# A change to a kernel

A Trainium2 kernel in raw Bass. Each change is traced through the code before it is run; then its result is given, and at the end why.

## The inputs

The reference program's inputs, by name, type and shape:

~~~text
x: float32 [4096, 128]
adj: float32 [4096, 4096]
L0_gnn_kernel: float32 [128, 128]
L0_gnn_bias: float32 [128]
L0_gnn_beta: float32 [4096]
L1_gnn_H_v: float32 [128, 1]
L2_gnn_W: float32 [128, 256]
L2_gnn_b: float32 [128]
L3_gnn_Wq: float32 [128, 128]
L3_gnn_bq: float32 [128]
L3_gnn_Wk: float32 [128, 128]
L3_gnn_bk: float32 [128]
L3_gnn_Wv: float32 [128, 128]
L3_gnn_bv: float32 [128]
L3_gnn_Ws: float32 [128, 128]
L3_gnn_bs: float32 [128]
L3_gnn_Wb: float32 [384, 1]
~~~

## The kernel

This version passes the check below. Parts that the changes do not touch are left out, as marked.

~~~python
from contextlib import ExitStack
import numpy as np
import concourse.bass as bass
from concourse import mybir
F32 = mybir.dt.float32
BF16 = mybir.dt.bfloat16
F16 = mybir.dt.float16
I32 = mybir.dt.int32
ALU = mybir.AluOpType
ACT = mybir.ActivationFunctionType
AX = mybir.AxisListType
P = 128
N = 4096
T = N // P
NB = 8
BW = N // NB
TB = BW // P
NQ = 4
MQ = T // NQ
SEEN = 2 * NQ
H = 4
C = P // H
NC = N // P
QC = 4
QW = QC * P
HALF = QC // 2
NP = N // QW
QUADS = T * NP
NBUF = 6
NBUF2 = 4
STEPS = -(-QUADS // NBUF)
BEHIND = 2 * (NBUF - 1)
FLAT = QUADS + 2 * NBUF
ZERO_ROW = NB * P * T * TB
DB = 3
DT = DB * TB
FIXED = (T - DT) // NBUF2 - 1
# ... lines 38 to 48 left out
def build(nc, x, adj_rows, k0, b0, beta, hv, w2, b2, wq, bq, wkvs, bkvs, wb, out, h1_table, h2_table, kv_table,
          adj_table, mask_table):
    ctx = ExitStack()
    with ctx:
        def sb(name, shape, dt=F32):
            return ctx.enter_context(nc.sbuf_tensor(name, shape, dt))
        def sem(name):
            return ctx.enter_context(nc.semaphore(name))
# ... lines 57 to 65 left out
        zeros = sb("zeros", [P, P])
# ... lines 67 to 77 left out
        h_t = sb("h_t", [P, TB, P + 1])
# ... lines 79 to 100 left out
        stage = sb("stage", [P, NBUF, QC], I32)
        adj_stage = sb("adj_stage", [P, 2, QC], I32)
        node_flat = sb("node_flat", [P, FLAT * QC], I32)
        posi = sb("posi", [P, TB, T], I32)
        sloti = sb("sloti", [P, TB, T], I32)
# ... lines 106 to 112 left out
        ends = sb("ends", [P, T + 1])
        bounds = sb("bounds", [P, T + 1], I32)
# ... lines 115 to 117 left out
        stepsi = sb("stepsi", [P, 2], I32)
# ... lines 119 to 124 left out
        quad_tile = sb("quad_tile", [P, 3 * P], I32)
        quad_first = sb("quad_first", [P, 3 * P])
        cap = sb("cap", [P, 3 * P])
# ... lines 128 to 133 stand in the diff
        half_sum = work[:, 16384:18432].rearrange("p (m n) -> p m n", m=MQ // 2)
        quarter_sum = work[:, 18432:19456].rearrange("p (m n) -> p m n", m=MQ // 4)
        hbeta = work[:, 19456:19968].rearrange("p (t f) -> p t f", t=TB)
        upd = work[:, 22528:23040].rearrange("p (t f) -> p t f", t=TB)
        inv = work[:, 23040:23044]
        ag = work[:, 29568:30592].rearrange("p (h c n) -> p h c n", h=4, c=HALF)
# ... lines 140 to 142 left out
        ac = work[:, 0:3072].rearrange("p (b c n) -> p b c n", b=NBUF, c=QC)
        hg1 = work[:, 3072:6168].rearrange("p (b c f) -> p b c f", b=NBUF, c=QC)
        hg2 = work[:, 2048:4096].rearrange("p (b c f) -> p b c f", b=NBUF2, c=QC)
        kvg = work[:, 0:6144].rearrange("p (b c f) -> p b c f", b=NBUF, c=QC)
        neg = work[:, 6168:6680]
        lgT = work[:, 6680:7704].rearrange("p (b c n) -> p b c n", b=2, c=QC)
        e = work[:, 8704:12800].rearrange("p (b h m) -> p b h m", b=2, h=H)
        e1 = e[:, :, 0, :]
        eT = work[:, 12800:14848].rearrange("p (c h n) -> p c h n", c=QC, h=H)
        kT = work[:, 14848:15360]
        ring2 = work[:, 4112:4112 + 4 * 4096].rearrange("p (q m n) -> p q m n", q=NQ, m=MQ)
# ... lines 154 to 174 left out
        slot_seen = sem("slot_seen")
# ... lines 176 to 181 left out
        list_read = sem("list_read")
        link_i = sem("link_i")
        link_t = sem("link_t")
        link_l = sem("link_l")
# ... lines 186 to 192 stand in the diff
        first_staged = sem("first_staged")
        staged2 = sem("staged2")
        ag_full = [sem(f"ag_full{h}") for h in range(4)]
        ag_stored = [sem(f"ag_stored{h}") for h in range(4)]
# ... lines 197 to 199 left out
        row_stored = [sem(f"row_stored{b}") for b in range(TB)]
# ... lines 201 to 247 left out
        post_done = {k: sem(f"post_done{k}") for k in (1, 2, 3)}
# ... lines 249 to 251 left out
        slot_full = [sem(f"slot_full{q}") for q in range(NQ)]
        slot_used = [sem(f"slot_used{q}") for q in range(NQ)]
        slot_summed = [sem(f"slot_summed{q}") for q in range(NQ)]
        agg_done = sem("agg_done")
# ... lines 256 to 259 left out
        primed = [flag_ready, flag_ready, slot_seen, agg_out, up_used, up_done, deg_done, place_read,
                  list_read, list_read, list_done, list_done, kT_done, kT_out, s_done, s_read,
# ... lines 262 to 273 left out
        def wait(eng, s, value):
            if isinstance(value, int) and value <= 0:
                return
            eng.wait_ge(s, value)
        def settle(eng):
            eng.nop(nofuse=True)
        def each_tile(eng, body, n=T):
            for b in range(TB):
                body(b, b)
            with eng.Fori(1, n // TB) as i:
                for b in range(TB):
                    body(TB * i + b, b)
        def overlapped(eng, head, tail, lead=1, n=T):
            for t in range(lead):
                head(t, t)
            for b in range(TB):
                head(b + lead, (b + lead) % TB)
                tail(b, b)
            with eng.Fori(1, n // TB - 1) as i:
                for b in range(TB):
                    head(TB * i + b + lead, (b + lead) % TB)
                    tail(TB * i + b, b)
            for b in range(TB):
                if b + lead < TB:
                    head(n - TB + b + lead, b + lead)
                tail(n - TB + b, b)
        def rows_stored(eng, k, t, b):
            wait(eng, row_stored[b], 4 * T * (k - 1) + 4 * (t - b))
        def wide_row(v):
            return v.rearrange("p (a f) -> p a f", a=1).to_broadcast([P, FT, P])
# ... lines 304 to 309 left out
        def turns_of(eng):
            return eng.value_load(stepsi[0:1, 0:1], min_val=1, max_val=STEPS)
        def each_quad(eng, body, last=None):
            last = turns_of(eng) if last is None else last
            with eng.Fori(0, last) as i:
                for b in range(NBUF):
                    body(Quad(i, b))
            return last
        def sparse_quads(eng, body, beside=None, between=None):
# ... lines 319 to 325 left out
            last = eng.value_load(stepsi[0:1, 1:2], min_val=FIXED + 1, max_val=MOST2)
            with eng.Fori(FIXED, last) as i:
                for b in range(NBUF2):
                    body(Quad(i, b, NBUF2))
            return last
        def first_sparse(eng):
            return eng.value_load(bounds[0:1, DT:DT + 1], min_val=DT, max_val=DT * NP)
# ... lines 333 to 337 left out
        def adj_loaded(eng, k, g, turns=None):
            parts = {1: 2, 2: 1, 3: 3}[k]
            copied = 16 if k != 2 and g.b < NBUF - 1 else 0
            done = 32 * loads_of_layer_1(g, turns) - copied if k == 3 else 0
            eng.wait_ge(ac_full[k][g.b], 16 * parts * (g.turn + 1) - copied + done)
# ... lines 343 to 348 stand in the diff
            def __init__(self, dve, s, per, turn=0):
                self.dve, self.s, self.per, self.base, self.n = dve, s, per, per * turn, 0
            def __call__(self, ins):
                self.n += 1
                assert self.n <= self.per
                ins.then_inc(self.s, 1)
                self.dve.wait_ge(self.s, self.base + self.n)
                settle(self.dve)
            def end(self):
                assert self.n == self.per, self.n
        def adj_block(nb, q):
            return adj_rows[bass.ds(nb * (P * T * TB), P * T * TB), :].rearrange(
                "(p m t) n -> p m (t n)", p=P, m=T)[:, q * MQ:(q + 1) * MQ, :]
        @block.sync
        def _(sp):
            block_rows = adj_block
# ... lines 365 to 367 left out
            for q in range(2):
                sp.dma_start(ring[:, q, :, :], block_rows(0, q)).then_inc(slot_full[q], 16)
            for dst, src in ((k0_sb[:, :], k0), (w2_sb[:, :, :], w2.rearrange("(a f) o -> f a o", a=2)),
                             (hv_bc[:, :], hv.rearrange("f a -> a f").to_broadcast([P, P])),
                             (beta_sb[:, :], beta.rearrange("(t p) -> p t", p=P)),
                             (wq_sb[:, :], wq), (bq_sb[:, :], bq.rearrange("(p a) -> p a", a=1)),
                             (b0_bc[:, :], b0.rearrange("(a f) -> a f", a=1).to_broadcast([P, P])),
                             (b2_bc[:, :], b2.rearrange("(a f) -> a f", a=1).to_broadcast([P, P])),
                             (wb_bc[:, :], wb.rearrange("f a -> a f").to_broadcast([P, 3 * P]))):
                with nc.allow_non_contiguous_dma(reason="small constants"):
                    sp.dma_start(dst, src).then_inc(ld, 16)
            for j, (w, b) in enumerate(zip(wkvs, bkvs)):
                sp.dma_start(wkvs_sb[:, j * P:(j + 1) * P], w).then_inc(ld, 16)
                sp.dma_start(bkvs_bc[:, j * P:(j + 1) * P],
# ... lines 382 to 402 stand in the diff
                        sp.wait_ge(ready, TB * i + b + 1)
                        rows = table[0:N, :].rearrange("(p m) f -> p m f", p=P)[:, bass.ds(TB * i + b, 1), :]
                        got = h_sb[:, TB * i + b, :] if k == 2 else row[:, b, :]
                        sp.dma_start(rows.rearrange("p m f -> p (m f)"), got).then_inc(row_stored[b], 16)
            def adj_read(eng, k, q):
                if k == 3:
                    eng.wait_ge(s_read, H * q + 1)
                else:
                    s, n = {1: (lgT_ready, 1), 2: (pv_done[2], 2)}[k]
                    eng.wait_ge(s, q + n)
            def load_adj(k):
                begin = first_sparse(sp) if k == 2 else 0
                bufs = BUFS[k]
                def load_index(g):
                    sp.dma_start(stage[:, g.b, :], node_flat[:, bass.ds(QC * g.q, QC)]).then_inc(ac_full[k][g.b], 16)
                def load(g):
                    q, b = g.q + begin, g.b
                    if k == 3:
                        t = quad_value(sp, quad_tile, q, T)
                        sp.dma_start(mk[:, b, :], mask_table[bass.ds(q * P, P), :]).then_inc(ac_full[k][b], 16)
                        sp.dma_start(qs[:, b, :], qT[:, bass.ds(t * P, P)]).then_inc(ac_full[k][b], 16)
                        return
                    sp.dma_start(ac[:, b, :, :], adj_table[bass.ds(q * P + P, P), :]
                                 .rearrange("p (c n) -> p c n", c=QC)).then_inc(ac_full[k][b], 16)
                def store_mask(g):
                    sp.wait_ge(mk_ready, g.q + 3)
                    settle(sp)
                    sp.dma_start(mask_table[bass.ds(g.q * P, P), :], mk[:, g.b, :]).then_inc(mk_stored[g.b], 16)
                def mask_stored(g):
                    sp.wait_ge(mk_stored[g.b], 16 * (g.turn + 1))
                    settle(sp)
                    sp.sem_inc(mk_free, 1)
# ... lines 435 to 445 left out
                if k == 1:
                    end = Quad(steps, 0)
                    sp.wait_ge(mk_ready, end.q + 3)
                    for n in range(NBUF - 1):
                        sp.dma_start(mask_table[bass.ds((end.q + n) * P, P), :], mk[:, 0, :]).then_inc(mk_all, 16)
                    sp.wait_ge(mk_all, 16 * (NBUF - 1))
                    settle(sp)
                for b in range(bufs - 1):
# ... lines 454 to 469 stand in the diff
                nodes_gathered(sp, 1, Quad(turns1, b))
            for q in range(NQ):
                sp.dma_start(ring2[:, q, :, :], block_rows(0, q)).then_inc(slot_full[q], 16)
            store_rows(2)
            load_adj(2)
            store_rows(3)
            sp.wait_ge(post_done[3], T + 1)
# ... lines 477 to 484 left out
        def _(pool):
            for s in primed:
                pool.sem_inc(s, 1)
            nc.gpsimd.iota(iota_s[:, :, :], [[1, P], [0, T]], 0, 0, True).then_inc(iotas, 1)
            nc.gpsimd.iota(iota_r[:, :], [[1, T]], -N // 2, T, True).then_inc(iotas, 1)
            nc.gpsimd.iota(iota_n[:, :], [[P, NC]], 0, 1, True).then_inc(iotas, 1)
            nc.gpsimd.iota(iota_j[:, :, :], [[0, TB], [QW, NP]], 0, 0, True).then_inc(iotas, 1)
            nc.gpsimd.iota(row0[:, :], [[P * T * TB, NB], [1, TB]], -ZERO_ROW, 0, True).then_inc(iotas, 1)
# ... lines 493 to 504 left out
            nc.gpsimd.memset(zeros[:, :], 0.0).then_inc(cst, 1)
            nc.gpsimd.memset(half_neg[:, :], 0.5 * NEG).then_inc(cst, 1)
            pool.wait_ge(cst, 4)
            nc.gpsimd.affine_select(out=ident[:, :], in_=ident[:, :], compare_op=ALU.not_equal, fill=1.0,
                                    base=0, pattern=[[-1, P]], channel_multiplier=1).then_inc(cst, 1)
            nc.gpsimd.memset(node_flat[:, :], N).then_inc(padded, 1)
# ... lines 511 to 550 stand in the diff
                first = pool.value_load(pairs[0:1, bass.ds(n, 1)], min_val=0, max_val=QUADS // 2)
                end = pool.value_load(pairs[0:1, bass.ds(n + 1, 1)], min_val=1, max_val=QUADS // 2)
# ... lines 553 to 567 stand in the diff
                bufs = BUFS[k]
                firsts = {1: NBUF - 1, 2: NBUF2, 3: NBUF - 1}
                def place_index(g):
                    nc.gpsimd.tensor_copy(stage[:, g.b, :], node_flat[:, bass.ds(QC * (g.q + begin), QC)]).then_inc(first_staged, 1)
                def gather(g):
# ... lines 573 to 575 left out
                    elif k == 2:
# ... lines 577 to 579 left out
                    settle(pool)
                    for c in range(QC):
                        nc.gpsimd.indirect_dma_start(
                            out=rows[:, b, c, :], out_offset=None, in_=table,
                            in_offset=bass.IndirectOffsetOnAxis(ap=stage[:, b, c:c + 1], axis=0)).then_inc(hg_full[k][b], 16)
# ... lines 585 to 591 left out
                for b in range(TB):
                    pool.wait_ge(row_stored[b], 4 * T * k)
                for b in range(bufs - 1):
                    gather(Quad(0, b, bufs))
                steps = sparse_quads(pool, step) if k == 2 else each_quad(pool, step, turns)
                for b in range(bufs - 1):
                    nodes_gathered(pool, k, Quad(steps, b, bufs), turns)
                    settle(pool)
# ... lines 600 to 606 stand in the diff
            nc.gpsimd.memset(acc3, 0.0).then_inc(state_reset[3], 1)
            gather_nodes(3)
        @block.scalar
        def _(act):
            def normalise(k):
# ... lines 612 to 614 left out
                def relu(t, b):
# ... lines 616 to 620 left out
                    to = h_sb[:, t, :] if k == 0 else h_t[:, b, 0:P]
                    nc.scalar.activation(to, x_sb[:, t, :], ACT.Relu, bias=nmean[:, bass.ds(t, 1)],
                                         scale=rstd[:, bass.ds(t, 1)]).then_inc(ht_ready[k], 1)
# ... lines 624 to 626 left out
                    nc.scalar.activation(hT[:, b % 2, :], ps[:, b % 2, 0:P], ACT.Copy).then_inc(hT_ready, 1)
                    if k == 3 and not (isinstance(t, int) and t == 0):
                        queries(t - 1, (b - 1) % TB)
                def queries(t, b):
# ... lines 631 to 638 stand in the diff
                    queries(T - 1, (T - 1) % TB)
            def dense_out(nb):
                act.wait_ge(agg_done, NB + nb + 1)
                act.wait_ge(dense_turned, nb)
                nc.scalar.activation(aggT2, ps[:, 4 + nb, :], ACT.Copy).then_inc(agg_out, 1)
            def use_exp():
                nc.scalar.activation(tiny[:, 0:1], ones[:, 0:1], ACT.Exp)
# ... lines 646 to 654 stand in the diff
                ins.then_inc(hbeta_ready, 1)
                act.wait_ge(flag_ready, nb + 1)
                for q in range(NQ):
                    act.wait_ge(slot_full[q], 16 * nb + 16)
                    for half in range(2):
                        act.wait_ge(slot_seen, SEEN * nb + 2 * q + half + 1)
                        settle(act)
                        for m in range(MQ // 2 * half, MQ // 2 * (half + 1)):
                            for t in range(TB):
                                ins = nc.scalar.activation(unread[:, m % (MQ // 2) * TB + t, :],
# ... lines 665 to 674 stand in the diff
                act.wait_ge(mx_ready[1], q + 2)
                act.wait_ge(eT_done[1], q + 1)
                act.wait_ge(pv_read[1], q + 1)
# ... lines 678 to 684 left out
            def turned1(g):
                act.wait_ge(eT_done[1], g.q + 2)
                act.wait_ge(pv_done[1], g.q + 2)
                nc.scalar.activation(eT[:, :, 0, :], ps[:, 3, :].rearrange("p (c n) -> p c n", c=QC),
# ... lines 689 to 699 left out
            for s in range(NQ, DB * NQ):
                nb, q = s // NQ, s % NQ
                act.wait_ge(slot_used[q] if q < NQ - 1 else agg_done, NB + nb)
                settle(act)
                act.dma_start(ring2[:, q, :, :], adj_block(nb, q)).then_inc(slot_full[q], 16)
                if q == NQ - 1:
# ... lines 706 to 726 left out
            def turned3(g, c):
                act.wait_ge(eT_done[3], QC * g.q + c + 2)
# ... lines 729 to 767 left out
        def _(dve):
# ... lines 769 to 772 left out
            def moments(k, count):
                if count is not None:
                    dve.wait_ge(stat_done[k], count)
                link = Link(dve, link_ln, 8, k)
# ... lines 777 to 789 left out
                link.end()
                nc.vector.tensor_copy(lnw[:, 0, :], nmean[:, :]).then_inc(ln_ready, 1)
            def node_terms(k):
                def score(t, b):
                    dve.wait_ge(ht_ready[1], t + 1)
                    wait(dve, post_done[1], t)
                    nc.vector.tensor_tensor_reduce(out=junk, in0=h_t[:, b, 0:P], in1=hv_bc[:, :], scale=1.0,
                                                   scalar=0.0, op0=ALU.mult, op1=ALU.add,
                                                   accum_out=h_t[:, b, P:P + 1]).then_inc(post_done[1], 1)
                def products(t, b):
# ... lines 800 to 810 left out
                    ins.then_inc(post_done[k], 1)
# ... lines 812 to 814 left out
            def mark(nb):
                dve.wait_ge(slot_seen, SEEN * nb + SEEN + 1)
                nc.vector.tensor_scalar(flag[:, :, :], seen_of(nb)[:, :, :], 0.0, None, ALU.not_equal).then_inc(flag_ready, 1)
            def place(nb):
# ... lines 819 to 843 left out
                link(nc.vector.tensor_scalar(pairs[:, bass.ds(2 * nb + 1, 2)], bounds[:, bass.ds(nb * TB + 2, TB // 2, step=2)], 1,
                                             None, ALU.logical_shift_right))
                link.end()
            def code(nb, j):
# ... lines 848 to 850 left out
                nc.vector.tensor_tensor(coded[:, b, 1, :, :], iota_c, chunk[:, j:j + 1, :]
                                        .to_broadcast([P, NC, T]), ALU.is_equal).then_inc(link_t, 1)
                nc.vector.tensor_tensor(onehot[:, b, :, :], iota_s[:, :, :], slot[:, j:j + 1, :]
                                        .to_broadcast([P, P, T]), ALU.is_equal)
                dve.wait_ge(link_t, n + 1)
                nc.vector.tensor_tensor(coded[:, b, 0, :, :], coded[:, b, 1, :, :], iota_r[:, :]
                                        .rearrange("p (a m) -> p a m", a=1).to_broadcast([P, NC, T]), ALU.mult).then_inc(coded_ready, 1)
# ... lines 858 to 860 left out
            def lists(nb, j):
                n = nb * TB + j
                link = Link(dve, link_l, 1, n)
                begin = dve.value_load(bounds[0:1, bass.ds(n, 1)], min_val=0, max_val=QUADS - NP)
                place = bass.ds(QC * begin, NC)
                dve.wait_ge(list_read, n + 2)
                dve.wait_ge(fold_done, n + 1)
                settle(dve)
                got, there = ps[:, 7 if j % 2 else 3, P:P + NC], present[:, j, :]
                nc.vector.scalar_tensor_tensor(idxf[:, 0, :], got, -0.5 * N, there, ALU.add, ALU.mult)
                link(nc.vector.scalar_tensor_tensor(idxf[:, 1, :], got, row0[:, bass.ds(n, 1)], there, ALU.add, ALU.mult))
                nc.vector.tensor_scalar(node_flat[:, place], idxf[:, 0, :], float(N), None, ALU.add)
                nc.vector.tensor_scalar(adj_flat[:, place], idxf[:, 1, :], float(TB), float(ZERO_ROW), ALU.mult,
                                        ALU.add).then_inc(list_read, 1)
                link.end()
            def number_quads():
                link = Link(dve, link_q, 12)
                ends_in = ends[:, 1:T + 1].rearrange("p (a t) -> p a t", a=1).to_broadcast([P, 3, T])
                nums = qnum[:, :].rearrange("p (c a) -> p c a", a=1).to_broadcast([P, 3, T])
# ... lines 880 to 885 left out
                first = begin
                link(nc.vector.tensor_tensor(first, qnum[:, :], begin, ALU.is_equal))
                for n, (v, table) in enumerate(((tile, quad_tile), (first, quad_first))):
# ... lines 889 to 894 left out
                    link(nc.vector.tensor_copy(table[:, :], ps[:, 1, 0:3 * P]))
                link(nc.vector.tensor_scalar(cap[:, :], quad_first[:, :], LOW - HIGH, HIGH, ALU.mult, ALU.add))
                link(nc.vector.tensor_tensor(sparse[:, :], ends[:, T:T + 1], ends[:, DT:DT + 1], ALU.subtract))
                nc.vector.tensor_scalar(below[:, :], step_at2[:, :], sparse[:, 0:1], None, ALU.is_lt)
                link(nc.vector.tensor_scalar(step_at[:, :], step_at[:, :], ends[:, T:T + 1], None, ALU.is_lt))
                nc.vector.tensor_reduce(steps[:, 0:1], step_at[:, :], AX.X, ALU.add)
                link(nc.vector.tensor_reduce(steps[:, 1:2], below[:, :], AX.X, ALU.add))
                link.end()
                nc.vector.tensor_copy(stepsi[:, :], steps[:, :]).then_inc(tables_ready, 1)
                dve.wait_ge(tables_ready, 1)
            def reduce_slot(nb, q):
                dve.wait_ge(slot_full[q], 16 * nb + 16 if not isinstance(nb, int) else 16 * (nb + 1))
                link = Link(dve, link_sum, 2, nb * NQ + q)
                link(nc.vector.tensor_tensor(half_sum, ring[:, q, 0:MQ // 2, :], ring[:, q, MQ // 2:MQ, :], ALU.add))
                link(nc.vector.tensor_tensor(quarter_sum, half_sum[:, 0:MQ // 4, :], half_sum[:, MQ // 4:MQ // 2, :], ALU.add))
                link.end()
                if q == 0:
                    dve.wait_ge(deg_done, nb + 1)
                nc.vector.tensor_tensor(degp[:, q, :], quarter_sum[:, 0, :], quarter_sum[:, 1, :],
                                        ALU.add).then_inc(slot_summed[q], 1)
            def update(nb):
                link = Link(dve, link_up, 3, nb)
                xs = x_sb[:, bass.ds(nb * TB, TB), :]
                got = ps[:, 1, :].rearrange("p (t f) -> p t f", t=TB)
                dve.wait_ge(deg_done, nb + 2)
                link(nc.vector.tensor_tensor(inv, ps[:, 6, 0:TB], beta_sb[:, bass.ds(nb * TB, TB)], ALU.add))
# ... lines 921 to 927 left out
                link(nc.vector.tensor_tensor(xs, upd, b0_bc[:, :].rearrange("p (a f) -> p a f", a=1)
                                             .to_broadcast([P, TB, P]), ALU.add))
                link.end()
                row_stats(1, nb)
            def block0(nb, last):
                for q in range(NQ):
                    reduce_slot(nb, q)
                    if last is not None:
                        if q == 0:
                            place(last)
                        else:
                            list_quarters(last, q - 1)
                        code(last, q)
                        if q == 0:
                            update(last)
                        if q > 1:
                            lists(last, q - 2)
                dve.wait_ge(agg_done, nb + 1)
                nc.vector.tensor_copy(aggT[:, :], ps[:, 0, :]).then_inc(agg_out, 1)
                mark(nb)
                if last is not None:
                    list_quarters(last, TB - 1)
                    lists(last, TB - 2)
                    lists(last, TB - 1)
            for i in range(2):
                dve.wait_ge(x_full[i], 16)
                for n in range(NB // 2):
                    row_stats(0, NB // 2 * i + n)
            moments(0, NB)
# ... lines 957 to 959 left out
            dve.wait_ge(padded, 3)
            link = Link(dve, link_s, 2)
# ... lines 962 to 964 left out
            link(nc.vector.tensor_scalar(row0[:, :], row0[:, :], 0.5 * N * TB, 1.0 / TB, ALU.add, ALU.mult))
            link.end()
            nc.vector.memset(ends[:, 0:1], 0.0)
            nc.vector.memset(pairs[:, 0:1], 0.0)
            nc.vector.memset(bounds[:, 0:1], 0.0).then_inc(bounds_ready, 1)
            dve.wait_ge(bounds_ready, 1)
            block0(0, None)
# ... lines 972 to 977 stand in the diff
            list_quarters(NB - 1, 0)
            code(NB - 1, 2)
            list_quarters(NB - 1, 1)
            lists(NB - 1, 0)
            code(NB - 1, 3)
            list_quarters(NB - 1, 2)
            lists(NB - 1, 1)
            list_quarters(NB - 1, 3)
            lists(NB - 1, 2)
            lists(NB - 1, 3)
            moments(1, NB)
# ... lines 989 to 992 left out
            def logits(g):
# ... lines 994 to 998 left out
                link = Link(dve, link_a, 1, q)
                link(nc.vector.tensor_scalar(neg, ac[:, b, :, :].rearrange("p c n -> p (c n)"), 0.0, NEG,
                                             ALU.is_equal, ALU.mult))
                link.end()
                for c in range(QC):
# ... lines 1004 to 1006 left out
            def maxima(g):
                q, b = g.q, g.b
                old = best[:, (b - 1) % NBUF:(b - 1) % NBUF + 1]
                capped = cap[:, bass.ds(q, 1)]
                dve.wait_ge(lg_done, q + 2)
                link = Link(dve, link_m, 2, q)
                link(nc.vector.tensor_reduce(want, ps[:, b % 2, :], AX.X, ALU.max))
                link(nc.vector.scalar_tensor_tensor(best[:, b:b + 1], old, capped, want, ALU.min, ALU.max))
                link.end()
                nc.vector.scalar_tensor_tensor(grown[:, b:b + 1], old, capped, best[:, b:b + 1], ALU.min, ALU.subtract)
                nc.vector.tensor_scalar(nbest[:, b:b + 1], best[:, b:b + 1], -1.0, None, ALU.mult).then_inc(mx_ready[1], 1)
            def add_up(g):
                q, b = g.q, g.b
                t = quad_value(dve, quad_tile, q, T)
                total = totals[:, bass.ds(t, 1), :].rearrange("p t a -> p (t a)")
                dve.wait_ge(al_ready[1], q + 2)
                dve.wait_ge(e_ready[1], q + 3)
                settle(dve)
                nc.vector.scalar_tensor_tensor(total, total, alpha[:, b:b + 1], part[:, b:b + 1], ALU.mult, ALU.add)
                dve.wait_ge(pv_done[1], q + 3)
                settle(dve)
# ... lines 1028 to 1030 left out
                settle(dve)
            def finish1():
                link = Link(dve, link_e[1], 1 + GROUPS)
# ... lines 1034 to 1044 left out
                link.end()
# ... lines 1046 to 1050 left out
            nc.vector.tensor_scalar(hmean, ps[:, 6, 0:P], 1.0 / N, None, ALU.mult).then_inc(post_done[1], 1)
            dve.wait_ge(post_done[1], T + 1)
            nc.vector.memset(sm[:, 3:3 + NBUF], 0.0)
            nc.vector.memset(totals[:, :, :], 1.0)
            nc.vector.tensor_copy(acc, hmean.rearrange("p (a f) -> p a f", a=1)
                                  .to_broadcast([P, T + 1, P])).then_inc(state_reset[1], 1)
# ... lines 1057 to 1060 left out
            end = Quad(each_quad(dve, step1), 0)
            dve.wait_ge(e_ready[1], end.q + 3)
            settle(dve)
# ... lines 1064 to 1067 left out
            def step2(g):
# ... lines 1069 to 1072 left out
                settle(dve)
                nc.vector.tensor_copy(stage[:, b, :], node_flat[:, bass.ds(QC * (ahead.q + begin2), QC)]).then_inc(staged2, 1)
                dve.wait_ge(pv_done[2], q + 3)
                settle(dve)
                nc.vector.tensor_tensor(acc[:, t, :], acc[:, t, :], ps[:, b, 0:P], ALU.add).then_inc(pv_read[2], 1)
                dve.wait_ge(pv_read[2], q + 3)
                settle(dve)
            link = Link(dve, link_w, 1)
            nc.vector.tensor_tensor(wb_bc[:, 0:P], wb_bc[:, 0:P], wb_bc[:, 2 * P:3 * P], ALU.add)
            link(nc.vector.tensor_tensor(wb_bc[:, P:2 * P], wb_bc[:, P:2 * P], wb_bc[:, 2 * P:3 * P], ALU.subtract))
            link.end()
            for n, rows in enumerate((wkvs_sb, bkvs_bc)):
                ins = nc.vector.tensor_tensor_reduce(out=junks[:, n, :], in0=rows[:, 2 * P:3 * P], in1=wb_bc[:, P:2 * P], scale=1.0,
                                                     scalar=0.0, op0=ALU.mult, op1=ALU.add,
                                                     accum_out=rows[:, 3 * P:3 * P + 1])
# ... lines 1088 to 1091 left out
            def add_block(nb):
                rows = acc[:, TB * nb:TB * nb + TB, :]
                dve.wait_ge(dense_turned, nb + 1)
                settle(dve)
                nc.vector.tensor_tensor(rows, rows, ps[:, 7, :].rearrange("p (t f) -> p t f", t=TB),
# ... lines 1097 to 1118 left out
            def scores(g):
                q, b = g.q, g.b
                if not isinstance(q, int):
                    dve.wait_ge(eT_done[3], QC * q - QC + 1)
# ... lines 1123 to 1138 left out
            def turned3(g, c):
                dve.wait_ge(eT_done[3], QC * g.q + c + 2)
# ... lines 1141 to 1214 left out
            nc.vector.memset(qT[:, T * P:(T + 1) * P], 0.0).then_inc(post_done[3], 1)
            dve.wait_ge(post_done[3], T)
# ... lines 1217 to 1224 left out
            end = Quad(each_quad(dve, step3, turns3), 0)
            dve.wait_ge(e_ready[3], H * end.q + H + 3)
# ... lines 1227 to 1229 left out
        def _(pe):
# ... lines 1231 to 1233 left out
            def project(k):
# ... lines 1235 to 1238 left out
                def turn(t, b):
                    pe.wait_ge(ht_ready[k], t + 1)
                    wait(pe, hT_ready, T * (k - 2) + t - 1)
                    nc.tensor.transpose(ps[:, b % 2, 0:P], h_t[:, b, 0:P], ident[:, :]).then_inc(tr_done, 1)
                def multiply(t, b):
                    pe.wait_ge(hT_ready, T * (k - 2) + t + 1)
                    wait(pe, post_done[k], t - 1)
                    rows, bank = hT[:, b % 2, :], 2 + b % 2
# ... lines 1247 to 1264 left out
            def a_list(nb, j):
                n = nb * TB + j
                pe.wait_ge(coded_ready, n + 1)
                pe.wait_ge(list_read, n + 1)
# ... lines 1269 to 1276 left out
            def block0(nb, last):
# ... lines 1278 to 1280 left out
                for q in range(NQ):
                    pe.wait_ge(slot_full[q], 16 * (nb + 1))
# ... lines 1283 to 1287 left out
                    if q < NQ - 1:
                        ins.then_inc(slot_used[q], 1)
                    else:
# ... lines 1291 to 1293 left out
                        ins.then_inc(agg_done, 1)
# ... lines 1295 to 1299 left out
                for q in range(NQ):
                    pe.wait_ge(slot_summed[q], nb + 1)
# ... lines 1302 to 1327 left out
            mm(ps[:, 6, 0:P], zeros[:, :], ident[:, :], start=False, stop=True).then_inc(mean_done, 1)
# ... lines 1329 to 1359 left out
            pe.wait_ge(post_done[2], T)
# ... lines 1361 to 1368 left out
            def dense(u):
                nb, m = u // T, u % T
                q = m // MQ
                if m % MQ == 0:
                    pe.wait_ge(slot_full[q], 16 * (NB + nb + 1))
                ins = mm(ps[:, 4 + nb, :], h_sb[:, m, :], ring2[:, q, m % MQ, :], start=(m == 0), stop=(m == T - 1))
                if m == T - 1:
                    ins.then_inc(agg_done, 1)
                elif m % MQ == MQ - 1:
                    ins.then_inc(slot_used[q], 1)
            def turn_block(nb):
                pe.wait_ge(agg_out, NB + nb + 2)
# ... lines 1381 to 1394 left out
            pe.wait_ge(post_done[3], T)
# ... lines 1396 to 1402 left out
            def scores(g):
# ... lines 1404 to 1407 left out
                for h in range(H):
                    rows = slice(C * h, C * h + C)
                    mm(ps[:, 1 + h, :], qs[rows, b, :], kT[rows, :], start=True, stop=True).then_inc(s_done, 1)
# ... lines 1411 to 1446 left out
def kernel(**inputs):
# ... lines 1448 to 1464 left out
    h1_table, h2_table, kv_table, adj_table = (
# ... lines 1466 to 1473 left out
~~~

## The check

Each version is built for the chip and then run in the instruction-level simulator with its race detector on. The run must end, and the outputs must be finite and agree with the reference within bounds. A version can fail by a data race, a semaphore race, a deadlock, NaN or inf, wrong values, a read of memory that it has not written, or a refusal by the build. The simulator fills memory that was never written with NaN and refuses most reads of bytes that still belong to an earlier tile. The race detector takes semaphore waits and drains, with what follows from them, as order. Queue order serves between TensorE's matmuls and transposes, except in the row-tile case below; on another engine it does not order a compute instruction's write after an earlier compute instruction's read, whatever the distance. It also counts as data races, when nothing orders them, two engines on one PSUM bank and 32-partition quadrant, reads included; two matmuls from different row tiles of one tiling mode into one bank and quadrant; and two Pool instructions in which different Q7 cores both read or both write the same 16 partitions, the cores being counted from each operand's start partition. A wait on an engine's compute instruction covers its earlier compute instructions. Most reads of SBUF or PSUM bytes last written under another tensor's name are refused, padding included.

## Change 1, to the kernel above

~~~diff
--- before.py
+++ after.py
@@ -128,6 +128,7 @@
         idxf = sb("idxf", [P, 2, NC])
         adj_flat = sb("adj_flat", [P, FLAT * QC], I32)
         pairs = sb("pairs", [P, 2 * NB + 1], I32)
+        last_pair = sb("last_pair", [P, 1], I32)
         ring = work[:, 0:4 * 4096].rearrange("p (q m n) -> p q m n", q=NQ, m=MQ)
         selfterm = work[:, 16384:20480].rearrange("p (t f) -> p t f", t=T)
         degp = work[:, 20480:22528].rearrange("p (q n) -> p q n", q=NQ)
@@ -186,7 +187,7 @@
         link_q = sem("link_q")
         link_s = sem("link_s")
         pads = sem("pads")
-        ag_all = sem("ag_all")
+        adj_pads = sem("adj_pads")
         padded = sem("padded")
         bounds_ready = sem("bounds_ready")
         adj_staged = sem("adj_staged")
@@ -343,6 +344,8 @@
         def nodes_gathered(eng, k, g, turns=None):
             done = 16 * QC * loads_of_layer_1(g, turns) if k == 3 else 0
             eng.wait_ge(hg_full[k][g.b], 16 * QC * (g.turn + 1) + done)
+        def half_gathered(eng, i, h):
+            eng.wait_ge(ag_full[h], 32 * i + (64 if h % 2 else 32))
         def quad_value(eng, table, q, most):
             return eng.value_load(table[0:1, bass.ds(q, 1)], min_val=0, max_val=most)
         class Link:
@@ -382,21 +385,21 @@
                              b.rearrange("(a f) -> a f", a=1).to_broadcast([P, P])).then_inc(ld, 16)
             for q in range(2, NQ):
                 sp.dma_start(ring[:, q, :, :], block_rows(0, q)).then_inc(slot_full[q], 16)
-            with sp.Fori(1, NB) as nb:
-                for q in range(NQ):
-                    sp.wait_ge(slot_used[q] if q < NQ - 1 else agg_done, nb)
-                    sp.wait_ge(slot_summed[q], nb)
-                    settle(sp)
-                    sp.wait_ge(slot_seen, SEEN * nb - SEEN + 2 * q + 3)
-                    sp.dma_start(ring[:, q, :, :], block_rows(nb, q)).then_inc(slot_full[q], 16)
+            def store_half(i, h):
+                sp.dma_start(adj_table[bass.ds((2 * i + h // 2) * P + P, P), h % 2 * HALF * P:(h % 2 + 1) * HALF * P]
+                             .rearrange("p (c n) -> p c n", c=HALF), ag[:, h, :, :]).then_inc(ag_stored[h], 16)
+            sp.wait_ge(padded, 3)
+            for h in range(4):
+                spare = (QUADS + BEHIND + 3 + h // 2) * P
+                sp.dma_start(adj_table[spare:spare + P, h % 2 * HALF * P:(h % 2 + 1) * HALF * P]
+                             .rearrange("p (c n) -> p c n", c=HALF), ag[:, h, :, :]).then_inc(ag_stored[h], 16)
             sp.wait_ge(cst, 5)
             for table, width in ((h1_table, P + 1), (h2_table, P), (kv_table, 2 * P)):
                 for lo in range(0, width, P):
                     hi = min(width, lo + P)
                     sp.dma_start(table[N:N + 1, lo:hi], zeros[0:1, 0:hi - lo]).then_inc(pads, 16)
             def store_rows(k):
-                table, row, ready = {1: (h1_table, h_t[:, :, :], post_done[1]),
-                                     2: (h2_table, None, post_done[2]),
+                table, row, ready = {2: (h2_table, None, post_done[2]),
                                      3: (kv_table, kvrow, post_done[3])}[k]
                 with sp.Fori(0, T // TB) as i:
                     for b in range(TB):
@@ -454,16 +457,23 @@
                     adj_loaded(sp, k, Quad(steps, b, bufs), steps)
                     settle(sp)
                 return steps
-            sp.wait_ge(list_read, T + 2)
-            settle(sp)
+            with sp.Fori(0, 2 * NB) as n:
+                sp.wait_ge(list_read, 2 * n + 4)
+                settle(sp)
+                first = sp.value_load(pairs[0:1, bass.ds(n, 1)], min_val=0, max_val=QUADS // 2)
+                end = sp.value_load(pairs[0:1, bass.ds(n + 1, 1)], min_val=1, max_val=QUADS // 2)
+                with sp.Fori(first, end) as i:
+                    for h in range(4):
+                        half_gathered(sp, i, h)
+                        settle(sp)
+                        store_half(i, h)
             last = sp.value_load(pairs[0:1, 2 * NB:2 * NB + 1], min_val=1, max_val=QUADS // 2)
-            for n in range(BEHIND):
-                sp.dma_start(adj_table[bass.ds(last * (2 * P) + (n + 3) * P, P), :].rearrange("p (c n) -> p c n", c=QC),
-                             zeros[:, :].rearrange("p (a n) -> p a n", a=1).to_broadcast([P, QC, P])).then_inc(pads, 16)
-            store_rows(1)
             sp.wait_ge(tables_ready, 1)
-            sp.wait_ge(pads, 16 * (5 + BEHIND))
-            sp.wait_ge(ag_all, 1)
+            sp.wait_ge(pads, 16 * 5)
+            sp.wait_ge(adj_pads, 16 * BEHIND)
+            for h in range(4):
+                sp.wait_ge(ag_stored[h], 16 * last + 16)
+                settle(sp)
             turns1 = load_adj(1)
             sp.wait_ge(link_e[1], 1)
             for b in range(NBUF - 1):
@@ -511,40 +521,31 @@
             nc.gpsimd.memset(adj_flat[:, :], ZERO_ROW).then_inc(padded, 1)
             nc.gpsimd.memset(ag[:, :, :, :], 0.0).then_inc(padded, 1)
             pool.wait_ge(padded, 3)
-            def store_half(i, h):
-                pool.dma_start(adj_table[bass.ds((2 * i + h // 2) * P + P, P), h % 2 * HALF * P:(h % 2 + 1) * HALF * P]
-                               .rearrange("p (c n) -> p c n", c=HALF), ag[:, h, :, :]).then_inc(ag_stored[h], 16)
-            for h in range(3):
-                spare = (QUADS + BEHIND + 3 + h // 2) * P
-                pool.dma_start(adj_table[spare:spare + P, h % 2 * HALF * P:(h % 2 + 1) * HALF * P]
-                               .rearrange("p (c n) -> p c n", c=HALF), ag[:, h, :, :]).then_inc(ag_stored[h], 16)
-            for n in range(2):
-                pool.dma_start(adj_table[(QUADS + BEHIND + 2) * P:(QUADS + BEHIND + 3) * P, n * HALF * P:(n + 1) * HALF * P]
-                               .rearrange("p (c n) -> p c n", c=HALF), ag[:, 3, :, :]).then_inc(ag_full[3], 16)
+            for h in (1, 3):
+                spare = (QUADS + BEHIND + 1 + h // 2) * P
+                for n in range(2):
+                    pool.dma_start(adj_table[spare:spare + P, n * HALF * P:(n + 1) * HALF * P]
+                                   .rearrange("p (c n) -> p c n", c=HALF), ag[:, h, :, :]).then_inc(ag_full[h], 16)
             def place_quad(i, n):
+                pool.wait_ge(ag_stored[2 * n], 16 * i + 16)
+                half_gathered(pool, i - 1, 2 * n + 1)
+                settle(pool)
                 nc.gpsimd.tensor_copy(adj_stage[:, n, :], adj_flat[:, bass.ds(2 * QC * i + QC * n, QC)]).then_inc(adj_staged, 1)
             def gather_half(i, h):
                 pool.wait_ge(adj_staged, 2 * i + h // 2 + 1)
-                pool.wait_ge(ag_stored[h], 16 * i + 16)
+                if h % 2:
+                    pool.wait_ge(ag_stored[h], 16 * i + 16)
                 settle(pool)
                 for c in range(HALF):
                     at = h % 2 * HALF + c
                     nc.gpsimd.indirect_dma_start(
                         out=ag[:, h, c, :], out_offset=None, in_=adj_rows,
                         in_offset=bass.IndirectOffsetOnAxis(ap=adj_stage[:, h // 2, at:at + 1], axis=0)).then_inc(ag_full[h], 16)
-            def half_gathered(i, h):
-                pool.wait_ge(ag_full[h], 32 * i + 32)
-                settle(pool)
             def gather_pair(i):
-                place_quad(i, 0)
-                gather_half(i, 0)
-                half_gathered(i, 3)
-                store_half(i - 1, 3)
-                place_quad(i, 1)
-                for h in range(1, 4):
-                    gather_half(i, h)
-                    half_gathered(i, h - 1)
-                    store_half(i, h - 1)
+                for n in range(2):
+                    place_quad(i, n)
+                    for h in (2 * n, 2 * n + 1):
+                        gather_half(i, h)
             with pool.Fori(0, 2 * NB) as n:
                 pool.wait_ge(list_read, 2 * n + 4)
                 settle(pool)
@@ -553,15 +554,9 @@
                 with pool.Fori(first, end) as i:
                     gather_pair(i)
             last = pool.value_load(pairs[0:1, 2 * NB:2 * NB + 1], min_val=1, max_val=QUADS // 2)
-            gather_pair(last)
-            half_gathered(last + 1, 3)
-            store_half(last, 3)
-            for h in range(3):
-                pool.wait_ge(ag_stored[h], 16 * last + 32)
+            for h in range(4):
+                half_gathered(pool, last - 1, h)
                 settle(pool)
-            pool.wait_ge(ag_stored[3], 16 * last + 32)
-            settle(pool)
-            pool.sem_inc(ag_all, 1)
             def gather_nodes(k):
                 rows, table = {1: (hg1, h1_table), 2: (hg2, h2_table), 3: (kvg, kv_table)}[k]
                 begin = first_sparse(pool) if k == 2 else 0
@@ -600,7 +595,7 @@
                 if k == 2:
                     pool.wait_ge(staged2, bufs * steps)
                     settle(pool)
-            pool.wait_ge(pads, 16 * (5 + BEHIND))
+            pool.wait_ge(pads, 16 * 5)
             gather_nodes(1)
             gather_nodes(2)
             pool.wait_ge(link_e[2], T // FT)
@@ -631,8 +626,14 @@
                     act.wait_ge(proj_done, T * (k - 2) + t + 1)
                     nc.scalar.activation(qT[:, bass.ds(t * P, P)], ps[:, 4 + b % 2, 0:P], ACT.Identity,
                                          bias=bq_sb[:, 0:1]).then_inc(q_out, 1)
-                if k in (0, 1):
+                def store_row(t, b):
+                    act.wait_ge(post_done[1], t + 1)
+                    rows = h1_table[0:N, :].rearrange("(p m) f -> p m f", p=P)[:, bass.ds(t, 1), :]
+                    act.dma_start(rows.rearrange("p m f -> p (m f)"), h_t[:, b, :]).then_inc(row_stored[b], 16)
+                if k == 0:
                     each_tile(act, relu)
+                elif k == 1:
+                    overlapped(act, relu, store_row, 2)
                 else:
                     overlapped(act, relu, features, 2)
                 if k == 3:
@@ -646,9 +647,17 @@
             normalise(0)
             act.wait_ge(ld, 16 * NLD)
             act.wait_ge(ht_ready[0], T)
-            def see(nb, b):
+            def load_quarter(nb, q):
+                act.wait_ge(slot_used[q] if q < NQ - 1 else agg_done, nb)
+                act.wait_ge(slot_summed[q], nb)
+                act.wait_ge(slot_seen, SEEN * nb - SEEN + 2 * q + 3)
+                settle(act)
+                act.dma_start(ring[:, q, :, :], adj_block(nb, q)).then_inc(slot_full[q], 16)
+            def see(nb, b, first=False, final=False):
                 act.wait_ge(agg_out, nb + 1)
                 settle(act)
+                if not first:
+                    load_quarter(nb, NQ - 1)
                 for t in range(TB):
                     ins = nc.scalar.activation(hbeta[:, t, :], h_sb[:, nb * TB + t, :], ACT.Copy,
                                                scale=beta_sb[:, bass.ds(nb * TB + t, 1)])
@@ -665,10 +674,20 @@
                                                            ring[:, q, m, t * P:(t + 1) * P], ACT.Abs,
                                                            accum_out=seen[:, b, t, q * MQ + m:q * MQ + m + 1])
                         ins.then_inc(slot_seen, 1)
-            with act.Fori(0, NB // 2) as i:
-                see(2 * i, 0)
+                    if q and not final:
+                        load_quarter(nb + 1, q - 1)
+            see(0, 0, first=True)
+            with act.Fori(0, NB // 2 - 1) as i:
                 see(2 * i + 1, 1)
+                see(2 * i + 2, 0)
+            see(NB - 1, 1, final=True)
             normalise(1)
+            act.wait_ge(list_read, T + 2)
+            settle(act)
+            last = act.value_load(pairs[0:1, 2 * NB:2 * NB + 1], min_val=1, max_val=QUADS // 2)
+            for n in range(BEHIND):
+                act.dma_start(adj_table[bass.ds(last * (2 * P) + (n + 1) * P, P), :].rearrange("p (c n) -> p c n", c=QC),
+                              zeros[:, :].rearrange("p (a n) -> p a n", a=1).to_broadcast([P, QC, P])).then_inc(adj_pads, 16)
             grown, nbest, alpha, part = (sm[:, 3 + NBUF * n:3 + NBUF * n + NBUF] for n in range(1, 5))
             def exps1(g):
                 q, b = g.q, g.b
@@ -972,6 +991,10 @@
             with dve.Fori(1, NB) as nb:
                 block0(nb, nb - 1)
             place(NB - 1)
+            link = Link(dve, link_s, 2, 1)
+            link(nc.vector.tensor_scalar(last_pair[:, :], ends[:, T:T + 1], 1.0, None, ALU.add))
+            link(nc.vector.tensor_scalar(pairs[:, 2 * NB:2 * NB + 1], last_pair[:, :], 1, None, ALU.logical_shift_right))
+            link.end()
             code(NB - 1, 0)
             update(NB - 1)
             code(NB - 1, 1)
~~~

### Trace

1. The hunks, in order.
 - `last_pair`, an I32 [P,1] in SBUF, is new.
 - `ag_all` goes and `adj_pads` comes.
 - `half_gathered(eng, i, h)` moves outside, with 64 as base for odd h and 32 for even.
 - SP loses the ring reload loop, and gains `store_half` and four dummy stores after `padded` 3. `store_rows` loses layer 1.
 - SP's tail gets the nested pair loop. The pad stores and `store_rows(1)` go, and new waits on `pads`, `adj_pads` and `ag_stored` come.
 - Pool keeps the gathers only, makes dummies for h 1 and 3, and drops the extra `gather_pair(last)`. Its later `pads` wait is 80.
 - ACT gets `store_row`, `load_quarter`, an unrolled `see` loop and the pad stores.
 - DVE rewrites `pairs[:, 2*NB]` through two links on `link_s`.

2. `ag_full` counts. For odd h, Pool issues two dummies, 32 in all. Pair i adds 2×16, so pair 0 ends at 64, pair 5 at 224, pair last-1 at 32·last+32. `half_gathered(0, odd)` waits 64, and at i=5 it waits 224. For even h there are no dummies: 32, 192, 32·last. Every target is the full sum of what has been issued. Can pair i+1 add before SP's wait for pair i is met? An odd half waits `ag_stored[h], 16 * i + 16`, and an even half follows `place_quad`, which waits `ag_stored[2n]` at the same value; SP makes that increment only after its own `ag_full` wait. No early increment can fill a count.

3. `ag_stored` counts. SP's dummy gives 16, and store i brings it to 16i+32. Pool for pair i waits 16i+16: 16 at i=0 (dummy), 96 at i=5 (store 4). SP's final wait of 16·last+16 is dummy plus last stores. Pool's `ag` memset comes before both dummies: SP has `sp.wait_ge(padded, 3)`, Pool the same wait. Gather 0 into an odd half must follow Pool's own dummy reads; `half_gathered(pool, -1, odd)` is 32 and covers both.

4. `adj_stage[:, n, :]` is rewritten at pair i. Its readers were the even and odd gathers of i-1. The odd ones are covered by `half_gathered(pool, i - 1, 2 * n + 1)`; the even ones by `ag_stored[2n]`, since SP's store waited for `ag_full[2n]`. The indirect gathers then wait `adj_staged` 2i+n+1, which also orders successive copies. Could SP and Pool wait on each other? Pool at pair i needs only stores of i-1, and SP for i-1 needs only gathers of i-1. No cycle forms.

5. DRAM blocks of `adj_table`. Pair i writes blocks 2i+1 and 2i+2, so the last real one is 2·last. ACT's pads write 2·last+1 to 2·last+10. At last=128 (QUADS=256) the end is QUADS+10. Pool dummies sit at QUADS+11 and +12, SP dummies at +13 and +14, in distinct halves. The old code reached +14 as well. Nothing overlaps.

6. Is the pad still long enough with one pair fewer? Old `last` was floor(Q/2) with an extra pair. DVE now computes (ends+1)>>1, so 2·last ≥ Q. Layer 1 covers at most ceil(Q/6)·6 quads plus five prefetched: the greatest index is Q+9, block Q+10. Written blocks reach 2·last+10 ≥ Q+10. Q=256: steps 43, greatest index 262, block 263, against 266. For odd Q the second half of the final pair reads `adj_flat` entries that hold `ZERO_ROW`, from the memset or from the list formula with `there` zero. Layer 2's shorter turns stay inside this.

7. The `pairs` rewrite. `place(NB-1)` ends with a linked write of columns 15 and 16, so the overwrite follows it. `link_s` was used with per 2 at turn 0; the new Link has turn 1, base 2, and two calls wait 3 and 4. `last_pair` is written and waited before the shift reads it. ends+1 ≤ 257 is exact in fp32 and lands in I32, and the shift has the same form as in `place`. Column 16 is first read at n=15 after `list_read` 34: two primes plus 32 lists, all later on DVE. ACT's read waits the same 34.

8. The ring reload on ACT. `load_quarter(nb+1, q-1)` after quarter q waits `slot_seen` 8nb+2(q-1)+3 = 8nb+2q+1. With one prime, that is reached when both halves of q-1 of block nb are done. For nb=0, q=1 it is 3: prime plus two. PE's and DVE's reads are covered by `slot_used` ≥ nb+1 and `slot_summed` ≥ nb+1. Quarter 3 loads at the start of `see(nb)` under `agg_done` nb, `slot_summed[3]` nb and `slot_seen` 8nb+1, all from block nb-1. The sequence is `see(0)`, then 1..6 in three trips, then 7: blocks 1 to 7, every quarter once. `slot_full[q]` gets its next increment only after PE, DVE and ACT met the earlier count.

9. Could ACT stall? Midway in `see(nb)` it needs `reduce_slot(nb, 0..2)` and PE's quarters 0..2. DVE between these does `place`, `code` and `update` of nb-1, whose `seen` input was marked before. `mark(nb)`, which needs ACT's quarter 3, stands after `agg_done` on DVE. Quarter 3's data is loaded at the start of `see(nb)`, after `agg_out` nb+1, which DVE increments before `mark(nb-1)`. PE's lines inside `block0` are partly left out; the printed waits show no dependence on later ACT work.

10. `store_row` on ACT. `overlapped(act, relu, store_row, 2)` issues relu 0,1, then relu 2, store 0, relu 3, store 1, relu 4. Relu 4 reuses slot 0; `rows_stored` for it asks 16, and store 0 is already issued. In the middle, t=18 follows store 15 in program and needs store 14. Tails end with 28..31. The row's final column comes from DVE's `post_done[1]`, waited as t+1, and DVE itself waited `ht_ready[1]`. Each `row_stored[b]` totals 8×16=128, Pool's `4 * T * k`. Relu's waits are in left-out lines, but the quantities they could count are unchanged.

11. `zeros` as ACT's pad source: Pool waits `cst` 4 before making `padded`, DVE waits `padded` before listing, ACT waits `list_read`, so the memset is ordered. `adj_pads` totals 160, waited in full by SP. `pads` has 2+1+2=5 stores, 80. `h1_table`'s zero row N is apart from rows 0..N-1.

12. Pool no longer waits for the last stores before `gather_nodes(1)`. It next writes `hg1`, work columns 3072 to 6168, while `ag` is 29568 to 30592. SP itself waits all four `ag_stored` before `load_adj(1)`, so later consumers of `ac` follow. The Trainium skill says DMAs sharing engines are not ordered without the completion semaphore; here that semaphore is waited.

13. Weighing: no failing place was found. The riskiest new access is ACT's ring overwrite while PE and DVE still read, closed by `act.wait_ge(slot_summed[q], nb)` with `slot_used` and `slot_seen`. Residual doubt lies in left-out relu and PE lines. The forecast is that the version passes.

Verdict before the run: it passes the check (chance of passing: 82 in 100).

### Result

The version passed the check.

## Why change 1 passed

A near version failed with a data race:

~~~text
RaceCondition: Single-core race (core 0)
WRITE(adj_stage) without proper synchronization with prior op READ(adj_stage) that updates ag_full0 to 16, but this WRITE only waited on ag_full0 >= 0.
Prior Instruction I-1480 :  PL DMACopy out=[dt.float32@work_set+29568:[[30592, 128], [1, 128]]] in=[dt.float32@in_adj_rows_set:[[128, 131200], [1, 128]], dt.int32@adj_stage_set:[[8, 128], [1, 1]], R[Pool_last_index_1478]] queue=qPoolDynamic mode=Copy oob_is_err=True cce_op=AluOpType.bypass single_packet=False ant_dge_precooked=False  update:S[ag_full0]+=16
[cut]
~~~

From that version to this one:

~~~diff
--- before.py
+++ after.py
@@ -345,4 +345,6 @@
             done = 16 * QC * loads_of_layer_1(g, turns) if k == 3 else 0
             eng.wait_ge(hg_full[k][g.b], 16 * QC * (g.turn + 1) + done)
+        def half_gathered(eng, i, h):
+            eng.wait_ge(ag_full[h], 32 * i + (64 if h % 2 else 32))
         def quad_value(eng, table, q, most):
             return eng.value_load(table[0:1, bass.ds(q, 1)], min_val=0, max_val=most)
@@ -463,5 +465,5 @@
                 with sp.Fori(first, end) as i:
                     for h in range(4):
-                        sp.wait_ge(ag_full[h], 32 * i + 32)
+                        half_gathered(sp, i, h)
                         settle(sp)
                         store_half(i, h)
@@ -520,9 +522,18 @@
             nc.gpsimd.memset(ag[:, :, :, :], 0.0).then_inc(padded, 1)
             pool.wait_ge(padded, 3)
+            for h in (1, 3):
+                spare = (QUADS + BEHIND + 1 + h // 2) * P
+                for n in range(2):
+                    pool.dma_start(adj_table[spare:spare + P, n * HALF * P:(n + 1) * HALF * P]
+                                   .rearrange("p (c n) -> p c n", c=HALF), ag[:, h, :, :]).then_inc(ag_full[h], 16)
             def place_quad(i, n):
+                pool.wait_ge(ag_stored[2 * n], 16 * i + 16)
+                half_gathered(pool, i - 1, 2 * n + 1)
+                settle(pool)
                 nc.gpsimd.tensor_copy(adj_stage[:, n, :], adj_flat[:, bass.ds(2 * QC * i + QC * n, QC)]).then_inc(adj_staged, 1)
             def gather_half(i, h):
                 pool.wait_ge(adj_staged, 2 * i + h // 2 + 1)
-                pool.wait_ge(ag_stored[h], 16 * i + 16)
+                if h % 2:
+                    pool.wait_ge(ag_stored[h], 16 * i + 16)
                 settle(pool)
                 for c in range(HALF):
@@ -545,5 +556,5 @@
             last = pool.value_load(pairs[0:1, 2 * NB:2 * NB + 1], min_val=1, max_val=QUADS // 2)
             for h in range(4):
-                pool.wait_ge(ag_full[h], 32 * last)
+                half_gathered(pool, last - 1, h)
                 settle(pool)
             def gather_nodes(k):
~~~

The place that broke in the near version is `adj_stage[:, n, :]`: `place_quad` overwrites the indices while indirect gathers of the previous pair may still be reading them. In this version `place_quad` first runs `pool.wait_ge(ag_stored[2 * n], 16 * i + 16)` and `half_gathered(pool, i - 1, 2 * n + 1)`. The second waits for the odd half's gathers directly. The first covers the even half's, because SP issues `store_half` only after its own `ag_full` wait.

The near version had neither line. Its `ag_stored` wait stood in `gather_half`, after the copy, so the copy could run while gathers still held the old indices. The message shows this: a WRITE of `adj_stage` against a Pool DMACopy reading `adj_stage` that updates `ag_full0` to 16, with the write having waited only on `ag_full0 >= 0`. The value 16 marks the first gather of half 0.

The two dummy stores out of each odd half of `ag` raise `ag_full[h]` by 32, so for i=0 the wait `32 * (i - 1) + 64` is 32, met by the dummies alone. SP's matching wait becomes 64, so the dummies cannot stand in for real gathers. The rule, from the message and the check's terms, is that a Pool copy over a gather's indices must be ordered after the gather's completion, by a wait or an explicit drain; issue order on Pool's queue is not enough.

On a chip. No chip run of this version is shown, and a pass in the simulator leaves that open.

The trace in hindsight. The forecast was right. Step 4 decided it: it names both readers of `adj_stage` and the wait that covers each; steps 2 and 3 supply the counts, which recount correctly (64 and 224 for odd, 32 and 192 for even).

Step 7 is false in "two primes plus 32 lists, all later on DVE": the 28 lists of blocks 0 to 6 run inside `block0`, before the rewrite of `pairs`, and only the four `lists(NB - 1, j)` come after it. Its conclusion holds, because `list_read` reaches 34 only with the last of those four.

The order in step 9 is right. Its "Midway in `see(nb)`" is only loose: the load after quarter q waits for q-1, so `reduce_slot(nb, 2)` is needed only after quarter 3.

Steps 9 and 10 leaned on left-out lines; the pass settles both for the simulator.

To carry over. When stores move from the queue that also gathers to another engine, check that each rewrite of the gather's index buffer still waits for completion of every gather that reads it, and recount any dummy increments against both waiting engines.
